# A change to a kernel

A Trainium2 kernel in raw Bass. Each change is traced through the code before it is run; then its result is given, and at the end why.

## The inputs

The reference program's inputs, by name, type and shape:

~~~text
x: float32 [16, 128, 256]
ctx_1024: float32 [16, 128, 256]
L0_xattn_w_q: float32 [256, 256]
L0_xattn_w_kv: float32 [256, 32]
L0_xattn_w_concat: float32 [256, 256]
L0_ffn_attn_nw: float32 [256]
L0_ffn_attn_nb: float32 [256]
L0_ffn_wg: float32 [256, 8]
L0_ffn_inter_w: float32 [8, 256, 1024]
L0_ffn_inter_b: float32 [8, 1024]
L0_ffn_output_w: float32 [8, 1024, 256]
L0_ffn_output_b: float32 [8, 256]
L0_ffn_res_inter_w: float32 [256, 1024]
L0_ffn_res_inter_b: float32 [1024]
L0_ffn_res_output_w: float32 [1024, 256]
L0_ffn_res_output_b: float32 [256]
L0_ffn_res_coef: float32 [256, 2]
~~~

## The kernel

This version passes the check below. Parts that the changes do not touch are left out, as marked.

~~~python
import concourse.bass as bass
from concourse import mybir
from contextlib import ExitStack
def xattn_moe_ffn_kernel(nc, x, ctx, w_q, w_kv, w_c, nw, nb, wg, inter_w, inter_b, output_w, output_b,
                         res_inter_w, res_inter_b, res_output_w, res_output_b, res_coef, out):
    f32 = mybir.dt.float32
    bf16 = mybir.dt.bfloat16
    u32 = mybir.dt.uint32
    ALU = mybir.AluOpType
    ACT = mybir.ActivationFunctionType
    AX = mybir.AxisListType.X
    P = 128
    NBATCH, L, D = x.shape
    S = NBATCH * L
    DH = w_kv.shape[1] // 2
    NH = D // DH
    E, _, F = inter_w.shape
    KC = D // P
    FC = F // P
    T = 2
    UT = T * P
    U = S // UT
    CAP = -(-S // E)
# ... lines 24 to 31 stand in the diff
    HG = NH // 4
    C2 = FC // 2
    NAO = 3
    NPS = 8
    SETS = 4
    SCALE = float(DH) ** -0.5
    ROW = D + 2
    R_RES, R_NW, R_NB = E * FC, E * FC + FC, E * FC + FC + KC
    NVEC = R_NB + KC
# ... lines 41 to 69 stand in the diff
        for b in range(T):
            add(own + 1.9 * (4 * b + 3 + 2) + 0.4, "o", u, b)
        add(own + 19.0, "oT", u)
# ... lines 73 to 96 stand in the diff
            for q in range(4):
# ... lines 98 to 104 stand in the diff
            return stack.enter_context(nc.sbuf_tensor(name, shape, dt))
        ident = sb("ident", [P, P], f32)
        tri = sb("tri", [P, P], bf16)
        ones = sb("ones", [P, P], bf16)
        past = sb("past", [P, NBATCH], f32)
        tokid = sb("tokid", [P, NBATCH], f32)
        desc = sb("desc", [P, T, E], f32)
        zrow = sb("zrow", [P, 2 * T, ROW], f32)
        mhalf = sb("mhalf", [P, T, 2], f32)
        vrow = sb("vrow", [NVEC, P], f32)
        vecT = sb("vecT", [P, NVEC], f32)
        resb = sb("resb", [P, D], f32)
        rbias = sb("rbias", [P, D], f32)
        xs = sb("xs", [P, NBATCH, D], f32)
        stats = sb("stats", [P, NBATCH, 6], f32)
        mv1 = sb("mv1", [P, NBATCH, 2], f32)
        va1 = sb("va1", [P, NBATCH], f32)
        rs1 = sb("rs1", [P, NBATCH], f32)
# ... lines 123 to 130 left out
        ao = sb("ao", [P, NAO, KC, UT], f32)
        h = sb("h", [P, 2, FC, UT], f32)
        yrow = sb("yrow", [P, 2, T, D], f32)
        ytmp = sb("ytmp", [P, T, D], f32)
        w1r = sb("w1r", [P, KC, F], f32)
        w2r = sb("w2r", [P, FC, D], f32)
        w1e = [sb(f"w1e{i}", [P, KC, F], f32) for i in range(2)]
        w2e = [sb(f"w2e{i}", [P, FC, D], f32) for i in range(2)]
        wg_raw = sb("wg_raw", [P, KC, NG], f32)
# ... lines 140 to 142 left out
        gkey = sb("gkey", [P, T, E], f32)
        gkm = sb("gkm", [P, T], f32)
        onehot = sb("onehot", [P, T, E], bf16)
        running = sb("running", [P, NBATCH + 1, E], bf16)
# ... lines 147 to 149 left out
        gloc = sb("gloc", [P, T, E], f32)
# ... lines 151 to 153 left out
        gs1 = sb("gs1", [P, T], f32)
        gw = sb("gw", [P, T], f32)
        att = ex.enter_context(ExitStack())
        ctxs = sb("ctxs", [P, 2, T, D], f32, att)
# ... lines 158 to 175 stand in the diff
        o_rows = sb("o_rows", [P, T, D], f32, att)
        oT_s = sb("oT", [P, KC, UT], f32, att)
        att.close()
        w1e += [sb(f"w1e{i}", [P, KC, F], f32) for i in range(2, SETS)]
        w2e += [sb(f"w2e{i}", [P, FC, D], f32) for i in range(2, SETS)]
        drow = sb("drow", [P, E, T, ROW], f32)
        rowid = sb("rowid", [P, E, T], u32)
        outb = sb("outb", [P, E, D], f32)
        def weights(n):
            return (w1r, w2r) if n < U else (w1e[(n - U) % SETS], w2e[(n - U) % SETS])
        def two(a):
            return a[:, :].rearrange("p (k t) -> p k t", k=KC)
        mbank = [ex.enter_context(nc.psum_tensor(f"mbank{i}", [P, 512], f32)) for i in range(2)]
        sbank = [ex.enter_context(nc.psum_tensor(f"sbank{i}", [P, 512], f32)) for i in range(2)]
        ubank = [ex.enter_context(nc.psum_tensor(f"ubank{i}", [P, 2, UT], f32)) for i in range(2)]
        pbank = [ex.enter_context(nc.psum_tensor(f"pbank{i}", [P, NH, 32], f32)) for i in range(2)]
        sems = {}
        def sem(name):
            if name not in sems:
                sems[name] = ex.enter_context(nc.semaphore(name))
            return sems[name]
        RING = {"m": mbank, "s": sbank, "u": ubank, "p": pbank}
        FREED = {
            "vec": ("vec_ready", lambda: 1),
            "ctxT": ("ctx_copied", lambda u: u + 1), "xT": ("x_copied", lambda u: u + 1),
            "q": ("q_resid", lambda u: u + 1), "kv": ("kv_copied", lambda u: u + 1),
            "vt": ("v_ready", lambda u: u + 1), "M": ("m_split", lambda u: u + 1),
            "oT": ("oT_copied", lambda u: u + 1), "proj": ("x1_ready", lambda u: u + 1),
            "cT": ("ao_ready", lambda n: n + 1), "lg": ("gate_read", lambda u: u + 1),
            "loc": ("loc_read", lambda u: u + 1), "down": ("down_read", lambda n, t: T * n + t + 1),
            "A": ("a_read", lambda u, g: G * u + g + 1), "B": ("b_exp", lambda u, g: G * u + g + 1),
            "up": ("gelu_done", lambda n, c: 2 * (C2 * n + c + 1)),
# ... lines 208 to 214 stand in the diff
            if kind == "core":
                return [("m", "cT") + k]
            if kind == "ein":
                return [("m", "cT", U + k[0])]
            if kind == "gate":
                return [("m", "lg") + k]
            if kind == "down":
                return [("m", "down") + k[:2]] if k[2] == 0 else []
            if kind in ("A", "B"):
                return [("s", kind) + k]
            if kind == "up":
                return [("u", "up") + k]
            if kind == "PV":
                return [("p", "PV", k[0], k[1] // HG)] if k[1] % HG == 0 else []
            return []
        place, before_it, held = {}, {}, {ring: [] for ring in RING}
        for step in plan:
            for ring, *key in uses(*step):
                key, line = tuple(key), held[ring]
                place[key] = RING[ring][len(line) % 2]
                before_it[key] = line[-2] if len(line) >= 2 else None
                line.append(key)
        block = ex.enter_context(nc.Block())
        @block.sync
        def _(sp):
            def small():
                sp.dma_start(xs[:, 0:T, :], x_v[0]).then_inc(sem("x_in0"), 16)
                sp.dma_start(ctxs[:, 0, :, :], ctx_v[0]).then_inc(sem("ctx_in0"), 16)
                sp.wait_ge(sem("wkv_zero"), 1)
                for part in range(2):
# ... lines 245 to 280 stand in the diff
                    sp.wait_ge(sem("down_done"), T * (U + e - SETS + 1))
                w1, w2 = weights(U + e if e >= 0 else 0)
                src1 = res_inter_w if e < 0 else inter_w[e]
                src2 = res_output_w if e < 0 else output_w[e]
                came = sem("wr_in" if e < 0 else f"we_in{e % SETS}")
                sp.dma_start(w1[:, :, :], src1.rearrange("(k p) f -> p k f", p=P)).then_inc(came, 16)
# ... lines 287 to 314 stand in the diff
                        sp.wait_ge(sem(f"disp_in{r}"), 16 * T * U // 2)
                sp.dma_start(drow[:, e, :, :], disp[e * CAP:(e + 1) * CAP, :].rearrange("(t p) d -> p t d", p=P))\
                  .then_inc(sem(f"drow_in{e}"), 16)
                sp.dma_start(outb[:, e, :], output_b[e].partition_broadcast(P)).then_inc(sem(f"outb_in{e}"), 16)
            def down(n, t, q):
                if n < U and q == 3:
                    sp.wait_ge(sem("down_read"), T * n + t + 1)
# ... lines 322 to 328 stand in the diff
                    calls[step[0]](*step[1:])
        @block.gpsimd
        def _(pool):
            done = [0]
            def own(ins):
                done[0] += 1
                ins.then_inc(sem("pool_step"), 1)
                pool.wait_ge(sem("pool_step"), done[0])
            def small():
                own(pool.memset(ident[:, :], 0.0))
                pool.affine_select(out=ident[:, :], in_=ident[:, :], compare_op=ALU.not_equal, fill=1.0, base=0,
                                   pattern=[[-1, P]], channel_multiplier=1).then_inc(sem("ident_ready"), 1)
                own(pool.memset(mhalf[:, :, :], -0.5))
                own(pool.memset(tri[:, :], 1.0))
                pool.affine_select(out=tri[:, :], in_=tri[:, :], compare_op=ALU.is_gt, fill=0.0, base=0,
                                   pattern=[[1, P]], channel_multiplier=-1).then_inc(sem("route_const"), 1)
                pool.memset(ones[:, :], 1.0).then_inc(sem("route_const"), 1)
                pool.memset(running[:, 0, :], 0.0).then_inc(sem("route_const"), 1)
                pool.iota(past[:, :], [[P, NBATCH]], base=E * CAP, channel_multiplier=1,
                          allow_small_or_imprecise_dtypes=True).then_inc(sem("route_const"), 1)
                own(pool.iota(tokid[:, :], [[P, NBATCH]], base=0, channel_multiplier=1,
                              allow_small_or_imprecise_dtypes=True))
                pool.iota(desc[:, :, :], [[0, T], [-1, E]], base=E, channel_multiplier=0,
                          allow_small_or_imprecise_dtypes=True).then_inc(sem("route_const"), 1)
                pool.memset(zrow[:, :, 0:D], 0.0).then_inc(sem("zrow_ready"), 1)
                pool.iota(zrow[:, :, D], [[P, 2 * T]], base=S, channel_multiplier=1,
                          allow_small_or_imprecise_dtypes=True).then_inc(sem("zrow_ready"), 1)
                pool.memset(zrow[:, :, D + 1], 0.0).then_inc(sem("zrow_ready"), 1)
# ... lines 357 to 366 stand in the diff
                                             ALU.subtract, ALU.mult)
# ... lines 368 to 379 stand in the diff
                pool.tensor_tensor(yy[:, c, :], va2[:, c, :], mhalf[:, :, :], ALU.pow).then_inc(sem("ln2_pow"), 1)
            def residual(u):
                c = slice(T * u, T * u + T)
# ... lines 383 to 385 left out
                pool.tensor_copy(core[:, u % 2, :, D], tokid[:, c]).then_inc(sem("tokid_ready"), 1)
                pool.tensor_scalar(oneplus[:, c], yy[:, c, 0], 1.0, None, ALU.add)
                own(pool.tensor_tensor(mrs[:, c], yy[:, c, 0], mv2[:, c, 0], ALU.mult))
                pool.wait_ge(sem("core_ready"), u + 1)
                for i in range(T * u, T * u + T):
                    own(pool.tensor_scalar(xs[:, i, :], xs[:, i, :], oneplus[:, i:i + 1], mrs[:, i:i + 1],
                                           ALU.mult, ALU.subtract))
            def combine(u):
                pool.wait_ge(sem("slot_ready"), u + 1)
                pool.wait_ge(sem("tokid_ready"), u + 1)
                if u == 0:
                    pool.wait_ge(sem("disp_zero"), 16 * (E // 2))
                    pool.wait_ge(sem("resb_in"), 16)
                for t in range(T):
                    i = T * u + t
                    pool.indirect_dma_start(out=disp[:, :], in_=core[:, u % 2, t, :], in_offset=None,
                                            out_offset=bass.IndirectOffsetOnAxis(ap=slot[:, i:i + 1], axis=0))\
                        .then_inc(sem(f"disp_in{u % 2}"), 16)
                for i in range(T * u, T * u + T):
                    own(pool.tensor_scalar(rbias[:, :], resb[:, :], coef0[:, i:i + 1], None, ALU.mult))
                    pool.tensor_tensor(xs[:, i, :], xs[:, i, :], rbias[:, :], ALU.add).then_inc(sem("xs_ready"), 1)
                    pool.wait_ge(sem("xs_ready"), i + 1)
            def down(n, t, q):
                e = n - U
                if e < 0 or q < 3:
                    return
                if e == 0 and t == 0:
                    pool.wait_ge(sem("acc_out"), 16 * (NBATCH + 1))
# ... lines 414 to 420 left out
            def end():
                for t in range(T):
                    pool.wait_ge(sem(f"y_out{t}"), 16 * E)
            calls = {"small": small, "ln1": ln1, "xn": norm_x, "kv": k_parts, "ln2": ln2, "core": residual,
                     "gw": combine, "down": down, "end": end}
            for step in plan:
                if step[0] in calls:
                    calls[step[0]](*step[1:])
        @block.tensor
        def _(pe):
            def claim(*key):
# ... lines 432 to 435 left out
                return place[key]
            def transposes(dst, src, done):
                for kc in range(KC):
                    for t in range(T):
                        o = kc * UT + t * P
                        last = nc.tensor.transpose(dst[:, o:o + P], src[:, t, kc * P:(kc + 1) * P], ident[:, :])
                last.then_inc(sem(done), 1)
            def product(dst, w, v):
                for kc in range(len(w)):
                    last = nc.tensor.matmul(dst, w[kc], v[kc], start=(kc == 0), stop=(kc == len(w) - 1))
# ... lines 446 to 452 stand in the diff
                nc.tensor.transpose(b[:, 0:NVEC], vrow[0:NVEC, :], ident[0:NVEC, 0:NVEC]).then_inc(sem("vec_done"), 1)
            def tr_ctx(u):
                pe.wait_ge(sem("ident_ready"), 1)
                pe.wait_ge(sem(f"ctx_in{u % 2}"), 16 * (u // 2 + 1))
                transposes(claim("ctxT", u), ctxs[:, u % 2, :, :], "ctxT_done")
            def tr_x(u):
                pe.wait_ge(sem("xn_ready"), u + 1)
                transposes(claim("xT", u), xn, "xT_done")
            def kv(u):
                if u == 0:
                    pe.wait_ge(sem("wkv_in"), 32)
                b = claim("kv", u)
                pe.wait_ge(sem("ctx_copied"), u + 1)
# ... lines 466 to 472 stand in the diff
                    last = product(b[:, m * UT:(m + 1) * UT], chunks(wq, slice(m * P, (m + 1) * P)), chunks(xT))
                last.then_inc(sem("q_done"), 1)
            def vt(u):
                b = claim("vt", u)
                pe.wait_ge(sem("kv_copied"), u + 1)
                for t in range(T):
                    last = nc.tensor.transpose(b[:, 32 * t:32 * t + 32], kv32[32:64, t * P:(t + 1) * P],
                                               ident[32:64, 32:64])
                last.then_inc(sem("v_done"), 1)
# ... lines 482 to 488 stand in the diff
                                            kstack[0:KS, r, bs], start=True, stop=True)
                last.then_inc(sem("a_done"), 1)
# ... lines 491 to 501 stand in the diff
                    .then_inc(sem("b_done"), 1)
            def weigh(u, g):
                k, t = G * u + g, g // HG
                if g % HG == 0:
                    claim("PV", u, t)
                b = place["PV", u, t]
                if g == 0:
                    pe.wait_ge(sem("v_ready"), u + 1)
                pe.wait_ge(sem("b_exp"), k + 1)
                for i in range(4):
                    last = nc.tensor.matmul(b[:, 4 * (g % HG) + i, 0:DH + 1], p32[:, k % NPS, i, :],
                                            v32[:, u % 2, t, :], start=True, stop=True)
                last.then_inc(sem("pv_done"), 1)
            def oT(u):
                b = claim("oT", u)
                pe.wait_ge(sem("o_ready"), T * (u + 1))
                transposes(b, o_rows, "oT_done")
            def proj(u):
# ... lines 520 to 523 left out
                for t in range(T):
                    last = product(b[:, t * D:(t + 1) * D], chunks(oT_s, slice(t * P, (t + 1) * P)), chunks(wc))
                last.then_inc(sem("proj_done"), 1)
            def cT(u):
                b = claim("cT", u)
                pe.wait_ge(sem("core_ready"), u + 1)
                transposes(b, core[:, u % 2, :, 0:D], "cT_done")
# ... lines 531 to 539 left out
            def loc(u):
# ... lines 541 to 544 left out
                for t in range(T):
                    o = b[:, t * E:(t + 1) * E]
# ... lines 547 to 549 left out
            def ein(e):
                b = claim("cT", U + e)
                pe.wait_ge(sem(f"drow_in{e}"), 16)
                transposes(b, drow[:, e, :, 0:D], "cT_done")
            def up(n, c):
                w1 = weights(n)[0]
                if c == 0:
# ... lines 557 to 559 left out
                    if n >= U:
                        e = n - U
                        pe.wait_ge(sem(f"we_in{e % SETS}"), 32 * (e // SETS + 1))
                b = claim("up", n, c)
# ... lines 564 to 567 left out
            def down(n, t, q):
                w2 = weights(n)[1]
                if q == 0:
                    claim("down", n, t)
                    pe.wait_ge(sem("gelu_done"), FC * (n + 1))
                b = place["down", n, t]
                for f in (2 * q, 2 * q + 1):
                    last = nc.tensor.matmul(b[:, 0:D], h[:, n % 2, f, t * P:(t + 1) * P], w2[:, f, :],
# ... lines 576 to 582 stand in the diff
                if step[0] in calls:
                    calls[step[0]](*step[1:])
        @block.scalar
# ... lines 586 to 591 stand in the diff
                    act.wait_ge(sem("kv_done"), u)
                copy(ctxT[:, :, :], two(place["ctxT", u])).then_inc(sem("ctx_copied"), 1)
            def x_copy(u):
                act.wait_ge(sem("xT_done"), u + 1)
                if u >= 1:
                    act.wait_ge(sem("q_done"), u)
                copy(xT[:, :, :], two(place["xT", u])).then_inc(sem("x_copied"), 1)
            def kv_copy(u):
                act.wait_ge(sem("kv_done"), u + 1)
                if u >= 1:
                    act.wait_ge(sem("k_parts"), u)
                    act.wait_ge(sem("v_done"), u)
# ... lines 604 to 616 stand in the diff
                act.wait_ge(sem("b_done"), k + 1)
                if k >= NPS:
                    act.wait_ge(sem("pv_done"), k - NPS + 1)
                nc.scalar.activation(p32[:, k % NPS, :, :], place["B", u, g][:, :].rearrange("p (h t) -> p h t", h=4),
                                     ACT.Exp, scale=SCALE).then_inc(sem("b_exp"), 1)
            def oT(u):
# ... lines 623 to 625 left out
                copy(oT_s[:, :, :], two(place["oT", u])).then_inc(sem("oT_copied"), 1)
            def affine(n):
# ... lines 628 to 630 left out
                if n >= NAO:
                    act.wait_ge(sem("up_done"), C2 * (n - NAO + 1))
                    act.wait_ge(sem("lg_done"), min(n - NAO + 1, U))
                for kc in range(KC):
                    ins = nc.scalar.activation(ao[:, n % NAO, kc, :], place["cT", n][:, kc * UT:(kc + 1) * UT],
                                               ACT.Identity, bias=vecT[:, R_NB + kc:R_NB + kc + 1],
                                               scale=vecT[:, R_NW + kc:R_NW + kc + 1])
                ins.then_inc(sem("ao_ready"), 1)
# ... lines 639 to 643 left out
            def up(n, c):
# ... lines 645 to 647 left out
                    act.wait_ge(sem("down_done"), T * (n - 1))
                for j in range(2):
                    f = 2 * c + j
# ... lines 651 to 657 stand in the diff
                    calls[step[0]](*step[1:])
        @block.vector
        def _(dve):
            V = nc.vector
            done = [0]
            def own(ins):
                done[0] += 1
                ins.then_inc(sem("dve_step"), 1)
                return done[0]
            def after(n):
                dve.wait_ge(sem("dve_step"), n)
            def small():
                V.memset(wkv[:, :, DH:32], 0.0)
                V.memset(wkv[:, :, 32 + DH:64], 0.0).then_inc(sem("wkv_zero"), 1)
                own(V.memset(v32[:, :, :, DH:DH + 1], 1.0))
                own(V.memset(kstack[KS:KS + 2, :, :], 1.0))
            def vectors():
                dve.wait_ge(sem("vec_done"), 1)
                V.tensor_copy(vecT[:, :], place["vec",][:, 0:NVEC]).then_inc(sem("vec_ready"), 1)
            def norm_stats(mv, u):
                for i in range(T * u, T * u + T):
                    n = own(V.bn_stats(stats[:, i, :], xs[:, i, :]))
                after(n)
                for i in range(T * u, T * u + T):
                    n = own(V.bn_aggr(mv[:, i, :], stats[:, i, :]))
                after(n)
            def ln1(u):
                c = slice(T * u, T * u + T)
# ... lines 686 to 700 stand in the diff
                if u >= 2:
                    dve.wait_ge(sem("pv_done"), G * (u - 1))
                V.tensor_copy(v32[:, u % 2, :, 0:DH], place["vt", u][:, 0:32 * T]
                              .rearrange("p (t d) -> p t d", t=T)[:, :, 0:DH]).then_inc(sem("v_ready"), 1)
            def score_max(u, g):
# ... lines 706 to 712 stand in the diff
                V.scalar_tensor_tensor(out=nmax[:, 1, :], in0=place["M", u][0:T * NH, 0:P], scalar=-1.0,
                                       in1=nmax[:, 0, :], op0=ALU.mult, op1=ALU.subtract).then_inc(sem("m_split"), 1)
            def o(u, b):
                bank = place["PV", u, b]
                dve.wait_ge(sem("pv_done"), G * u + HG * (b + 1))
                if u >= 1 and b == 0:
                    dve.wait_ge(sem("oT_done"), u)
                after(own(V.reciprocal(o_rec[:, b, :], bank[:, :, DH])))
                V.tensor_tensor(o_rows[:, b, :].rearrange("p (h d) -> p h d", d=DH), bank[:, :, 0:DH],
                                o_rec[:, b, :].unsqueeze(2).broadcast_to([P, NH, DH]), ALU.mult)\
                    .then_inc(sem("o_ready"), 1)
            def proj(u):
                c = slice(T * u, T * u + T)
                dve.wait_ge(sem("proj_done"), u + 1)
                V.tensor_tensor(xs[:, c, :], xs[:, c, :], place["proj", u][:, :].rearrange("p (t d) -> p t d", t=T),
                                ALU.add).then_inc(sem("x1_ready"), 1)
            def ln2(u):
# ... lines 730 to 733 left out
                V.tensor_scalar(va2[:, c, 1], mv2[:, c, 1], 1.0 + 1e-12, 1e-17, ALU.mult, ALU.add)\
                    .then_inc(sem("ln2_var"), 1)
            def normed(u):
# ... lines 737 to 739 left out
                for t in range(T):
                    i = T * u + t
                    ins = V.tensor_scalar(core[:, u % 2, t, 0:D], xs[:, i, :], mv2[:, i, 0:1], yy[:, i, 1:2],
                                          ALU.subtract, ALU.mult)
                ins.then_inc(sem("core_ready"), 1)
            def gate(u):
# ... lines 746 to 750 left out
                L3 = place["lg", u][:, 0:T * NG].rearrange("p (t g) -> p t g", t=T)
                d = gd[:, u % 2, :, :]
                own(V.reduce_max(gmax[:, :, 0], L3[:, :, 0:E], AX))
                after(own(V.reduce_max(gmax[:, :, 1], L3[:, :, E:NG], AX)))
                V.tensor_tensor(d[:, :, 0:E], L3[:, :, 0:E], gmax[:, :, 0:1].broadcast_to([P, T, E]), ALU.subtract)
                V.tensor_tensor(d[:, :, E:NG], L3[:, :, E:NG], gmax[:, :, 1:2].broadcast_to([P, T, 2]),
                                ALU.subtract).then_inc(sem("gate_read"), 1)
                dve.wait_ge(sem("gate_read"), u + 1)
                after(own(V.scalar_tensor_tensor(out=gkey[:, :, :], in0=d[:, :, 0:E], scalar=0.0, in1=desc[:, :, :],
                                                 op0=ALU.is_ge, op1=ALU.mult)))
# ... lines 761 to 769 left out
                after(own(V.tensor_scalar(gbase[:, :], gkm[:, :], -float(CAP), float(E * CAP), ALU.mult, ALU.add)))
                own(V.tensor_tensor(gbase[:, :], gbase[:, :], past[:, i:i + T], ALU.subtract))
            def place_rows(u):
# ... lines 773 to 775 left out
                b = place["loc", u][:, 0:T * E].rearrange("p (t e) -> p t e", t=T)
                V.tensor_tensor(gloc[:, :, :], b, onehot[:, :, :], ALU.mult).then_inc(sem("loc_read"), 1)
                dve.wait_ge(sem("loc_read"), u + 1)
                after(own(V.reduce_sum(gl[:, :], gloc[:, :, :], AX)))
                own(V.tensor_scalar(gkeep[:, u % 2, :], gl[:, :], float(CAP), None, ALU.is_lt))
                after(own(V.tensor_tensor(gs0[:, :], gbase[:, :], gl[:, :], ALU.add)))
                after(own(V.tensor_tensor(gs1[:, :], gs0[:, :], gkeep[:, u % 2, :], ALU.mult)))
                own(V.tensor_tensor(slot[:, i:i + T], gs1[:, :], past[:, i:i + T], ALU.add))
            def gate_weight(u):
                i = T * u
                dve.wait_ge(sem("gate_exp"), u + 1)
                own(V.reduce_sum(gsum[:, :, 0], ge[:, :, 0:E], AX))
                after(own(V.reduce_sum(gsum[:, :, 1], ge[:, :, E:NG], AX)))
                after(own(V.reciprocal(grec[:, :, :], gsum[:, :, :])))
                own(V.tensor_tensor(coef0[:, i:i + T], ge[:, :, E], grec[:, :, 1], ALU.mult))
                n = own(V.tensor_tensor(gw[:, :], ge[:, :, E + 1], grec[:, :, 1], ALU.mult))
                V.tensor_tensor(gs0[:, :], grec[:, :, 0], gkeep[:, u % 2, :], ALU.mult).then_inc(sem("ge_read"), 1)
                after(n)
                dve.wait_ge(sem("ge_read"), u + 1)
                V.tensor_tensor(core[:, u % 2, :, D + 1], gw[:, :], gs0[:, :], ALU.mult).then_inc(sem("slot_ready"), 1)
            def rowids(e):
                dve.wait_ge(sem(f"drow_in{e}"), 16)
                V.tensor_copy(rowid[:, e, :], drow[:, e, :, D]).then_inc(sem("rowid_ready"), 1)
            def down(n, t, q):
# ... lines 800 to 802 left out
                b = place["down", n, t][:, 0:D]
                if n < U:
                    i = T * n + t
                    dve.wait_ge(sem("xs_ready"), i + 1)
                    V.scalar_tensor_tensor(out=xs[:, i, :], in0=b, scalar=coef0[:, i:i + 1], in1=xs[:, i, :],
                                           op0=ALU.mult, op1=ALU.add).then_inc(sem("down_read"), 1)
                else:
                    e = n - U
                    if t == 0:
                        dve.wait_ge(sem(f"outb_in{e}"), 16)
                    V.tensor_tensor(ytmp[:, t, :], b, outb[:, e, :], ALU.add).then_inc(sem("down_read"), 1)
                    dve.wait_ge(sem("down_read"), T * n + t + 1)
                    if e >= 2:
# ... lines 816 to 822 stand in the diff
                if step[0] in calls:
                    calls[step[0]](*step[1:])
_INS = ['x', 'ctx_1024', 'L0_xattn_w_q', 'L0_xattn_w_kv', 'L0_xattn_w_concat', 'L0_ffn_attn_nw', 'L0_ffn_attn_nb',
        'L0_ffn_wg', 'L0_ffn_inter_w', 'L0_ffn_inter_b', 'L0_ffn_output_w', 'L0_ffn_output_b', 'L0_ffn_res_inter_w',
        'L0_ffn_res_inter_b', 'L0_ffn_res_output_w', 'L0_ffn_res_output_b', 'L0_ffn_res_coef']
def kernel(**inputs):
# ... lines 829 to 834 left out
    for name in _INS:
        a = _np.ascontiguousarray(inputs[name])
        arrays[f"in_{name}"] = a
        args.append(nc.dram_tensor(f"in_{name}", a.shape, _mybir.dt.from_np(a.dtype), kind="ExternalInput").ap())
    nb, l, d = inputs['x'].shape
    args.append(nc.dram_tensor("out_rows", (nb * l + 512, d), _mybir.dt.float32, kind="ExternalOutput").ap())
# ... lines 841 to 843 left out
~~~

## The check

Each version is built for the chip and then run in the instruction-level simulator with its race detector on. The run must end, and the outputs must be finite and agree with the reference within bounds. A version can fail by a data race, a semaphore race, a deadlock, NaN or inf, wrong values, a read of memory that it has not written, or a refusal by the build. The simulator fills memory that was never written with NaN and refuses most reads of bytes that still belong to an earlier tile. The race detector takes semaphore waits and drains, with what follows from them, as order. Queue order serves between TensorE's matmuls and transposes, except in the row-tile case below; on another engine it does not order a compute instruction's write after an earlier compute instruction's read, whatever the distance. It also counts as data races, when nothing orders them, two engines on one PSUM bank and 32-partition quadrant, reads included; two matmuls from different row tiles of one tiling mode into one bank and quadrant; and two Pool instructions in which different Q7 cores both read or both write the same 16 partitions, the cores being counted from each operand's start partition. A wait on an engine's compute instruction covers its earlier compute instructions. Most reads of SBUF or PSUM bytes last written under another tensor's name are refused, padding included.

## Change 1, to the kernel above

~~~diff
--- before.py
+++ after.py
@@ -24,8 +24,6 @@
     assert CAP == UT and L == P and KC == 2
     N = U + E
     REP = 6
-    QPART = (0, 0, 0, 1, 1, 2)
-    KPART = (0, 1, 2, 0, 1, 0)
     KS = REP * DH
     NG = E + 2
     G = 4 * T
@@ -41,29 +39,35 @@
     x_v = x.rearrange("(u t) p d -> u p t d", t=T)
     ctx_v = ctx.rearrange("(u t) p d -> u p t d", t=T)
     out_v = out.rearrange("(b p) d -> b p d", p=P)
-    dram_q = nc.dram_tensor("dram_q", [2, 3, D, UT], bf16).ap()
+    dram_q = nc.dram_tensor("dram_q", [2, REP, P, KC * UT], bf16).ap()
+    dram_k = nc.dram_tensor("dram_k", [2, REP, DH, UT], bf16).ap()
     disp = nc.dram_tensor("dispatched", [E * CAP + S, ROW], f32).ap()
     PERIOD = 32.0
+    OWN = [0.0, 15.0, 36.0, 64.0]
+    while len(OWN) < U + 3:
+        OWN.append(OWN[-1] + PERIOD)
     steps = []
     def add(time, *step):
         steps.append((time, len(steps), step))
     add(-200, "small")
+    add(-60, "late")
+    add(-33, "vec")
     for u in range(U):
-        own = PERIOD * u
-        front = own - 2 * PERIOD if u != 1 else -30.0 - 24.0
-        if u >= 1:
-            add(front - PERIOD - 4, "load", u)
-        add(front + 10, "ln1", u)
-        add(front + 11, "xn", u)
-        add(front + 23.0, "ctxT", u)
-        add(front + 23.4, "xT", u)
-        add(front + 23.8, "kv", u)
-        add(front + 24.8, "q", u)
-        add(front + 27.0, "vt", u)
-        add(front + 28.5, "stack", u)
+        own = OWN[u]
+        if u >= 2:
+            add(own - 76, "load", u)
+        add(own - 54, "ln1", u)
+        add(own - 53, "xn", u)
+        add(own - 41.0, "ctxT", u)
+        add(own - 40.6, "xT", u)
+        add(own - 40.2, "kv", u)
+        add(own - 38.5, "q", u)
+        add(own - 37.0, "qrest", u)
+        add(own - 36.4, "vt", u)
+        add(max(own - 35.5, OWN[u - 2] + 14.6 if u >= 2 else -100), "stack", u)
         for g, phase in enumerate((16.0, 16.1, 18.0, 18.1, 19.8, 21.0, 21.5, 22.0)):
-            add(own - PERIOD + phase, "A", u, g)
-        add(own - PERIOD + 26.1, "M", u)
+            add(own - 32.0 + phase, "A", u, g)
+        add(own - 7.1, "M", u)
         for g in range(G):
             add(own + 1.9 * g, "B", u, g)
             add(own + 1.9 * (g + 2) + 0.3, "PV", u, g)
@@ -73,24 +77,24 @@
         add(own + 20.0, "proj", u)
         add(own + 20.4, "ln2", u)
         add(own + 25.0, "core", u)
-        add(own + 27.0, "gate", u)
+        add(own + 26.5, "gate", u)
         add(own + 31.0, "loc", u)
         add(own + PERIOD + 15.0 if u + 1 < U else own + 31.1, "gw", u)
-        mlp = own + PERIOD
         for c, phase in enumerate((17.6, 19.1, 20.9, 27.1)):
-            add(mlp + phase, "up", u, c)
-        mlp += PERIOD
+            add(OWN[u + 1] + phase, "up", u, c)
         for t in range(T):
             for q in range(4):
-                add(mlp + 1.9 * (4 * t + q) + 0.6, "down", u, t, q)
-    add(-180, "wload", -1)
-    add(2 * PERIOD, "wload", 0)
-    add(3 * PERIOD, "wload", 1)
-    add(U * PERIOD + 0.1, "wload", 2)
-    add(U * PERIOD + 0.2, "wload", 3)
+                add(OWN[u + 2] + 1.9 * (4 * t + q) + 0.6, "down", u, t, q)
+    for b in range(E // 2):
+        add((-30.0, -29.0, -0.5, -0.4)[b], "zero", b)
+    add(0.5, "wload", -1)
+    add(OWN[3] + 16.0, "wload", 0)
+    add(OWN[4] + 16.0, "wload", 1)
+    add(OWN[U - 1] + 31.3, "wload", 2)
+    add(OWN[U - 1] + 31.4, "wload", 3)
     for e in range(E):
-        own = (U + 1) * PERIOD + 16.0 * (e + 1)
-        add((U + 1) * PERIOD + 8.3 if e == 0 else own - 8.0, "ein", e)
+        own = OWN[U + 1] + 16.0 * (e + 1)
+        add(OWN[U + 1] + 8.3 if e == 0 else own - 8.0, "ein", e)
         for c, phase in enumerate((0.0, 4.0, 8.0, 12.0)):
             add(own + phase, "up", U + e, c)
         for t in range(T):
@@ -98,7 +102,7 @@
                 add(own + 16.0 + 1.0 + 8.0 * t + 0.1 * q, "down", U + e, t, q)
         if e + SETS < E:
             add(own + 16.0 + 12.5, "wload", e + SETS)
-    add((U + E + 4) * PERIOD, "end")
+    add(1e6, "end")
     plan = [step for _, _, step in sorted(steps)]
     with ExitStack() as ex:
         def sb(name, shape, dt, stack=ex):
@@ -158,18 +162,19 @@
         xn = sb("xn", [P, T, D], f32, att)
         ctxT = sb("ctxT", [P, KC, UT], f32, att)
         xT = sb("xT", [P, KC, UT], f32, att)
+        wq_raw = sb("wq_raw", [P, KC, D], f32, att)
         wq = sb("wq", [P, KC, D], f32, att)
         wkv = sb("wkv", [P, KC, 64], f32, att)
         wc = sb("wc", [P, KC, D], f32, att)
         qres = sb("qres", [P, KC, UT], f32, att)
-        qpart = sb("qpart", [P, 3, KC, UT], bf16, att)
+        qpart = sb("qpart", [P, 2, 3, KC, UT], bf16, att)
         kv32 = sb("kv32", [64, UT], f32, att)
         kres = sb("kres", [DH, UT], f32, att)
-        kpart = sb("kpart", [DH, 3, UT], bf16, att)
+        kpart = sb("kpart", [DH, 2, REP, UT], bf16, att)
         v32 = sb("v32", [P, 2, T, DH + 1], f32, att)
         qstack = sb("qstack", [KS + 2, 2, NH, UT], bf16, att)
         kstack = sb("kstack", [KS + 2, 2, UT], bf16, att)
-        smax = sb("smax", [P, T * NH], f32, att)
+        smax = sb("smax", [P, NH, T], f32, att)
         nmax = sb("nmax", [T * NH, 2, P], bf16, att)
         p32 = sb("p32", [P, NPS, 4, P], f32, att)
         o_rec = sb("o_rec", [P, T, NH], f32, att)
@@ -208,7 +213,7 @@
             "PV": ("o_ready", lambda u, b: T * u + b + 1),
         }
         def uses(kind, *k):
-            if kind == "small":
+            if kind == "vec":
                 return [("m", "vec")]
             if kind in ("ctxT", "xT", "q", "kv", "vt", "M", "oT", "proj", "loc"):
                 return [("m", kind) + k]
@@ -245,36 +250,34 @@
                     sp.dma_start(wkv[:, :, 32 * part:32 * part + DH],
                                  w_kv[:, part * DH:(part + 1) * DH].rearrange("(k p) n -> p k n", p=P))\
                       .then_inc(sem("wkv_in"), 16)
-                sp.dma_start(wq[:, :, :], w_q.rearrange("(k p) n -> p k n", p=P)).then_inc(sem("wq_in"), 16)
+                sp.dma_start(wq_raw[:, :, :], w_q.rearrange("(k p) n -> p k n", p=P)).then_inc(sem("wq_in"), 16)
                 sp.dma_start(xs[:, T:2 * T, :], x_v[1]).then_inc(sem("x_in1"), 16)
                 sp.dma_start(ctxs[:, 1, :, :], ctx_v[1]).then_inc(sem("ctx_in1"), 16)
+            def late():
                 sp.dma_start(vrow[0:R_RES, :], inter_b.rearrange("e (c p) -> (e c) p", p=P)).then_inc(sem("vec_in"), 16)
                 sp.dma_start(vrow[R_RES:R_NW, :], res_inter_b.rearrange("(c p) -> c p", p=P))\
                   .then_inc(sem("vec_in"), 16)
                 sp.dma_start(vrow[R_NW:R_NB, :], nw.rearrange("(c p) -> c p", p=P)).then_inc(sem("vec_in"), 16)
                 sp.dma_start(vrow[R_NB:NVEC, :], nb.rearrange("(c p) -> c p", p=P)).then_inc(sem("vec_in"), 16)
-            def late():
                 sp.dma_start(wc[:, :, :], w_c.rearrange("(k p) n -> p k n", p=P)).then_inc(sem("wc_in"), 16)
                 sp.dma_start(wg_raw[:, :, 0:E], wg.rearrange("(k p) n -> p k n", p=P)).then_inc(sem("wg_in"), 16)
                 sp.dma_start(wg_raw[:, :, E:NG], res_coef.rearrange("(k p) n -> p k n", p=P))\
                   .then_inc(sem("wg_in"), 16)
                 sp.dma_start(resb[:, :], res_output_b.partition_broadcast(P)).then_inc(sem("resb_in"), 16)
-                sp.wait_ge(sem("zrow_ready"), 3)
-                for b in range(E // 2):
-                    sp.dma_start(disp[b * 2 * CAP:(b + 1) * 2 * CAP, :].rearrange("(t p) d -> p t d", p=P),
-                                 zrow[:, :, :]).then_inc(sem("disp_zero"), 16)
-                sp.dma_start(out[S:S + 2 * CAP, :].rearrange("(t p) d -> p t d", p=P), zrow[:, :, 0:D])\
-                  .then_inc(sem("acc_out"), 16)
+            def zero(b):
+                if b == 0:
+                    sp.wait_ge(sem("zrow_ready"), 3)
+                sp.dma_start(disp[b * 2 * CAP:(b + 1) * 2 * CAP, :].rearrange("(t p) d -> p t d", p=P),
+                             zrow[:, :, :]).then_inc(sem("disp_zero"), 16)
+                if b + 1 == E // 2:
+                    sp.dma_start(out[S:S + 2 * CAP, :].rearrange("(t p) d -> p t d", p=P), zrow[:, :, 0:D])\
+                      .then_inc(sem("acc_out"), 16)
             def load(u):
-                if u == 1:
-                    return
                 sp.wait_ge(sem("ln1_var"), u - 1)
                 sp.dma_start(xs[:, T * u:T * u + T, :], x_v[u]).then_inc(sem(f"x_in{u % 2}"), 16)
                 sp.wait_ge(sem("ctxT_done"), u - 1)
                 sp.dma_start(ctxs[:, u % 2, :, :], ctx_v[u]).then_inc(sem(f"ctx_in{u % 2}"), 16)
             def wload(e):
-                if e < 0:
-                    late()
                 if e == 2:
                     sp.wait_ge(sem("x1_ready"), U)
                 if e >= SETS:
@@ -287,28 +290,28 @@
                 sp.dma_start(w2[:, :, :], src2.rearrange("(c p) d -> p c d", p=P)).then_inc(came, 16)
             def stack(u):
                 r = u % 2
-                sp.wait_ge(sem("q_parts"), u + 1)
-                if u >= 2:
-                    sp.wait_ge(sem(f"stack_in{r}"), 12 * 16 * (u // 2))
-                sp.dma_start(dram_q[r].rearrange("a (m p) t -> p a m t", p=P), qpart[:, :, :, :])\
-                  .then_inc(sem("q_spill"), 16)
                 sp.wait_ge(sem("k_parts"), u + 1)
                 if u >= 2:
+                    sp.wait_ge(sem(f"stack_in{r}"), 2 * 16 * (u // 2))
+                sp.dma_start(dram_k[r].rearrange("a d t -> d a t"), kpart[:, r, :, :]).then_inc(sem(f"k_spill{r}"), 16)
+                sp.wait_ge(sem("q_parts"), u + 1)
+                row = 0
+                for parts in (3, 2, 1):
+                    sp.dma_start(dram_q[r, row:row + parts].rearrange("a p c -> p a c"),
+                                 qpart[:, r, 0:parts, :, :].rearrange("p a m t -> p a (m t)")).then_inc(sem(f"q_spill{r}"), 16)
+                    row += parts
+                if u >= 2:
                     sp.wait_ge(sem("b_done"), G * (u - 1))
-                for i, part in enumerate(KPART):
-                    sp.dma_start(kstack[i * DH:(i + 1) * DH, r, :], kpart[:, part, :])\
-                      .then_inc(sem(f"stack_in{r}"), 16)
-                sp.wait_ge(sem("q_spill"), 16 * (u + 1))
-                for i, part in enumerate(QPART):
-                    sp.dma_start(qstack[i * DH:(i + 1) * DH, r, :, :],
-                                 dram_q[r, part].rearrange("(h d) t -> d h t", d=DH))\
-                      .then_inc(sem(f"stack_in{r}"), 16)
+                sp.wait_ge(sem(f"k_spill{r}"), 16 * (u // 2 + 1))
+                sp.dma_start(kstack[0:KS, r, :], dram_k[r].rearrange("a d t -> (a d) t")).then_inc(sem(f"stack_in{r}"), 16)
+                sp.wait_ge(sem(f"q_spill{r}"), 3 * 16 * (u // 2 + 1))
+                sp.dma_start(qstack[0:KS, r, :, :].rearrange("r h t -> r (h t)"),
+                             dram_q[r].rearrange("a (d h) c -> (a d) (h c)", d=DH)).then_inc(sem(f"stack_in{r}"), 16)
             def maxima(u):
                 sp.wait_ge(sem("m_split"), u + 1)
-                for b in range(T):
-                    for part in range(2):
-                        sp.dma_start(qstack[KS + part:KS + part + 1, u % 2, :, b * P:(b + 1) * P],
-                                     nmax[b * NH:(b + 1) * NH, part, :]).then_inc(sem(f"m_in{u % 2}"), 16)
+                for part in range(2):
+                    sp.dma_start(qstack[KS + part:KS + part + 1, u % 2, :, :].rearrange("o h (b p) -> o (h b) p", p=P),
+                                 nmax[:, part, :]).then_inc(sem(f"m_in{u % 2}"), 16)
             def expert_in(e):
                 if e == 0:
                     for r in range(2):
@@ -322,7 +325,7 @@
                     sp.dma_start(out_v[T * n + t], xs[:, T * n + t, :]).then_inc(sem("acc_out"), 16)
             def end():
                 sp.wait_ge(sem("acc_out"), 16 * (NBATCH + 1))
-            calls = {"small": small, "load": load, "wload": wload, "stack": stack, "M": maxima, "ein": expert_in,
+            calls = {"small": small, "late": late, "zero": zero, "load": load, "wload": wload, "stack": stack, "M": maxima, "ein": expert_in,
                      "down": down, "end": end}
             for step in plan:
                 if step[0] in calls:
@@ -357,10 +360,12 @@
             def ln1(u):
                 c = slice(T * u, T * u + T)
                 pool.wait_ge(sem("ln1_var"), u + 1)
-                own(pool.tensor_tensor(rs1[:, c], va1[:, c], mhalf[:, :, 0], ALU.pow))
+                pool.tensor_tensor(rs1[:, c], va1[:, c], mhalf[:, :, 0], ALU.pow).then_inc(sem("ln1_rs"), 1)
+                pool.wait_ge(sem("ln1_rs"), u + 1)
             def norm_x(u):
-                if u >= 1:
-                    pool.wait_ge(sem("xT_done"), u)
+                if u == 0:
+                    return
+                pool.wait_ge(sem("xT_done"), u)
                 for t in range(T):
                     i = T * u + t
                     ins = pool.tensor_scalar(xn[:, t, :], xs[:, i, :], mv1[:, i, 0:1], rs1[:, i:i + 1],
@@ -368,12 +373,13 @@
                 ins.then_inc(sem("xn_ready"), 1)
             def k_parts(u):
                 pool.wait_ge(sem("kv_copied"), u + 1)
-                if u >= 1:
-                    pool.wait_ge(sem(f"stack_in{(u - 1) % 2}"), 12 * 16 * ((u - 1) // 2 + 1))
-                own(pool.tensor_copy(kpart[:, 0, :], kv32[0:DH, :]))
-                own(pool.tensor_tensor(kres[:, :], kv32[0:DH, :], kpart[:, 0, :], ALU.subtract))
-                own(pool.tensor_copy(kpart[:, 1, :], kres[:, :]))
-                pool.tensor_tensor(kpart[:, 2, :], kres[:, :], kpart[:, 1, :], ALU.subtract).then_inc(sem("k_parts"), 1)
+                if u >= 2:
+                    pool.wait_ge(sem(f"k_spill{u % 2}"), 16 * (u // 2))
+                k = kpart[:, u % 2, :, :]
+                own(pool.tensor_copy(k[:, 0:3, :], kv32[0:DH, :].unsqueeze(1).broadcast_to([DH, 3, UT])))
+                own(pool.tensor_tensor(kres[:, :], kv32[0:DH, :], k[:, 0, :], ALU.subtract))
+                own(pool.tensor_copy(k[:, 3:5, :], kres[:, :].unsqueeze(1).broadcast_to([DH, 2, UT])))
+                pool.tensor_tensor(k[:, 5, :], kres[:, :], k[:, 3, :], ALU.subtract).then_inc(sem("k_parts"), 1)
             def ln2(u):
                 c = slice(T * u, T * u + T)
                 pool.wait_ge(sem("ln2_var"), u + 1)
@@ -446,7 +452,7 @@
                 return last
             def chunks(a, cols=slice(None)):
                 return [a[:, kc, cols] for kc in range(KC)]
-            def small():
+            def vectors():
                 pe.wait_ge(sem("ident_ready"), 1)
                 pe.wait_ge(sem("vec_in"), 64)
                 b = claim("vec")
@@ -466,7 +472,7 @@
                 product(b[0:64, 0:UT], chunks(wkv), chunks(ctxT)).then_inc(sem("kv_done"), 1)
             def q(u):
                 if u == 0:
-                    pe.wait_ge(sem("wq_in"), 16)
+                    pe.wait_ge(sem("wq_ready"), KC)
                 b = claim("q", u)
                 pe.wait_ge(sem("x_copied"), u + 1)
                 for m in range(KC):
@@ -482,7 +488,7 @@
             def score_max(u, g):
                 r, bs = u % 2, slice((g // HG) * P, (g // HG + 1) * P)
                 if g == 0:
-                    pe.wait_ge(sem(f"stack_in{r}"), 12 * 16 * (u // 2 + 1))
+                    pe.wait_ge(sem(f"stack_in{r}"), 2 * 16 * (u // 2 + 1))
                 b = claim("A", u, g)
                 for i in range(4):
                     last = nc.tensor.matmul(b[:, i * P:(i + 1) * P], qstack[0:KS, r, 4 * (g % HG) + i, bs],
@@ -491,11 +497,11 @@
             def max_rows(u):
                 b = claim("M", u)
                 pe.wait_ge(sem("a_read"), G * (u + 1))
-                nc.tensor.transpose(b[0:T * NH, 0:P], smax[:, :], ident[:, :]).then_inc(sem("m_done"), 1)
+                nc.tensor.transpose(b[0:T * NH, 0:P], smax[:, :, :].rearrange("p h b -> p (h b)"), ident[:, :]).then_inc(sem("m_done"), 1)
             def scores_T(u, g):
                 r, bs = u % 2, slice((g // HG) * P, (g // HG + 1) * P)
                 if g == 0:
-                    pe.wait_ge(sem(f"m_in{r}"), 4 * 16 * (u // 2 + 1))
+                    pe.wait_ge(sem(f"m_in{r}"), 2 * 16 * (u // 2 + 1))
                 b = claim("B", u, g)
                 hs = 4 * (g % HG)
                 nc.tensor.matmul(b[:, :], kstack[:, r, bs], qstack[:, r, hs:hs + 4, bs], start=True, stop=True)\
@@ -576,7 +582,7 @@
                                             start=(f == 0), stop=(f == FC - 1))
                 if q == 3:
                     last.then_inc(sem("down_done"), 1)
-            calls = {"small": small, "ctxT": tr_ctx, "xT": tr_x, "kv": kv, "q": q, "vt": vt, "A": score_max,
+            calls = {"vec": vectors, "ctxT": tr_ctx, "xT": tr_x, "kv": kv, "q": q, "vt": vt, "A": score_max,
                      "M": max_rows, "B": scores_T, "PV": weigh, "oT": oT, "proj": proj, "core": cT, "gate": lg,
                      "loc": loc, "ein": ein, "up": up, "down": down}
             for step in plan:
@@ -586,6 +592,11 @@
         def _(act):
             def copy(dst, src, scale=1.0):
                 return nc.scalar.activation(dst, src, ACT.Copy, scale=scale)
+            def small():
+                act.wait_ge(sem("wq_in"), 16)
+                for kc in range(KC):
+                    copy(wq[:, kc, :].rearrange("p (m d h) -> p m d h", m=KC, d=DH),
+                         wq_raw[:, kc, :].rearrange("p (h m d) -> p m d h", m=KC, d=DH)).then_inc(sem("wq_ready"), 1)
             def ctx_copy(u):
                 act.wait_ge(sem("ctxT_done"), u + 1)
                 if u >= 1:
@@ -604,13 +615,13 @@
                 copy(kv32[:, :], place["kv", u][0:64, 0:UT]).then_inc(sem("kv_copied"), 1)
             def q_first(u):
                 act.wait_ge(sem("q_done"), u + 1)
-                if u >= 1:
-                    act.wait_ge(sem("q_spill"), 16 * u)
-                copy(qpart[:, 0, :, :], two(place["q", u])).then_inc(sem("q_hi"), 1)
+                if u >= 2:
+                    act.wait_ge(sem(f"q_spill{u % 2}"), 3 * 16 * (u // 2))
+                copy(qpart[:, u % 2, 0, :, :], two(place["q", u])).then_inc(sem("q_hi"), 1)
             def max_rows(u):
                 act.wait_ge(sem("m_done"), u + 1)
                 if u >= 1:
-                    act.wait_ge(sem(f"m_in{(u - 1) % 2}"), 4 * 16 * ((u - 1) // 2 + 1))
+                    act.wait_ge(sem(f"m_in{(u - 1) % 2}"), 2 * 16 * ((u - 1) // 2 + 1))
                 copy(nmax[:, 0, :], place["M", u][0:T * NH, 0:P], -1.0).then_inc(sem("m_hi"), 1)
             def scores_T(u, g):
                 k = G * u + g
@@ -651,7 +662,7 @@
                     col = (R_RES if n < U else (n - U) * FC) + f
                     nc.scalar.activation(h[:, n % 2, f, :], place["up", n, c][:, j, :], ACT.Gelu_apprx_tanh,
                                          bias=vecT[:, col:col + 1]).then_inc(sem("gelu_done"), 1)
-            calls = {"ctxT": ctx_copy, "xT": x_copy, "kv": kv_copy, "q": q_first, "M": max_rows, "B": scores_T,
+            calls = {"small": small, "ctxT": ctx_copy, "xT": x_copy, "kv": kv_copy, "q": q_first, "M": max_rows, "B": scores_T,
                      "oT": oT, "core": affine, "ein": lambda e: affine(U + e), "gw": gate_exp, "up": up}
             for step in plan:
                 if step[0] in calls:
@@ -686,15 +697,22 @@
                 dve.wait_ge(sem(f"x_in{u % 2}"), 16 * (u // 2 + 1))
                 norm_stats(mv1, u)
                 V.tensor_scalar(va1[:, c], mv1[:, c, 1], 1e-5, None, ALU.add).then_inc(sem("ln1_var"), 1)
-                if u == 0:
-                    vectors()
+            def norm_x(u):
+                if u >= 1:
+                    return
+                dve.wait_ge(sem("ln1_rs"), u + 1)
+                for t in range(T):
+                    ins = V.tensor_scalar(xn[:, t, :], xs[:, t, :], mv1[:, t, 0:1], rs1[:, t:t + 1],
+                                          ALU.subtract, ALU.mult)
+                ins.then_inc(sem("xn_ready"), 1)
             def q_rest(u):
                 dve.wait_ge(sem("q_hi"), u + 1)
-                V.tensor_tensor(qres[:, :, :], two(place["q", u]), qpart[:, 0, :, :], ALU.subtract)\
+                part = qpart[:, u % 2, :, :, :]
+                V.tensor_tensor(qres[:, :, :], two(place["q", u]), part[:, 0, :, :], ALU.subtract)\
                     .then_inc(sem("q_resid"), 1)
                 dve.wait_ge(sem("q_resid"), u + 1)
-                after(own(V.tensor_copy(qpart[:, 1, :, :], qres[:, :, :])))
-                V.tensor_tensor(qpart[:, 2, :, :], qres[:, :, :], qpart[:, 1, :, :], ALU.subtract)\
+                after(own(V.tensor_copy(part[:, 1, :, :], qres[:, :, :])))
+                V.tensor_tensor(part[:, 2, :, :], qres[:, :, :], part[:, 1, :, :], ALU.subtract)\
                     .then_inc(sem("q_parts"), 1)
             def vt(u):
                 dve.wait_ge(sem("v_done"), u + 1)
@@ -706,7 +724,8 @@
                 if u >= 1 and g == 0:
                     dve.wait_ge(sem("m_done"), u)
                 dve.wait_ge(sem("a_done"), G * u + g + 1)
-                V.reduce_max(smax[:, 4 * g:4 * g + 4], place["A", u, g][:, :].rearrange("p (h t) -> p h t", h=4), AX)\
+                hs = 4 * (g % HG)
+                V.reduce_max(smax[:, hs:hs + 4, g // HG], place["A", u, g][:, :].rearrange("p (h t) -> p h t", h=4), AX)\
                     .then_inc(sem("a_read"), 1)
             def max_rows(u):
                 dve.wait_ge(sem("m_hi"), u + 1)
@@ -816,7 +835,7 @@
                         dve.wait_ge(sem(f"y_out{t}"), 16 * (e - 1))
                     V.tensor_scalar(yrow[:, e % 2, t, :], ytmp[:, t, :], drow[:, e, t, D + 1:ROW], None, ALU.mult)\
                         .then_inc(sem("y_ready"), 1)
-            calls = {"small": small, "ln1": ln1, "q": q_rest, "vt": vt, "A": score_max, "M": max_rows, "o": o,
+            calls = {"small": small, "vec": vectors, "ln1": ln1, "xn": norm_x, "qrest": q_rest, "vt": vt, "A": score_max, "M": max_rows, "o": o,
                      "proj": proj, "ln2": ln2, "core": normed, "gate": gate, "loc": place_rows, "gw": gate_weight,
                      "ein": rowids, "down": down}
             for step in plan:
~~~

### Trace

1. The diff, hunk by hunk.
   - Constants: `QPART`/`KPART` go.
   - Plan: `dram_q` becomes `[2, REP, P, KC*UT]` and `dram_k` is new. `OWN = [0, 15, 36, 64, ...]` replaces the uniform `PERIOD * u`. The times of load, ln1, q, qrest, vt, stack, A, M, gate, up, down, zero, wload, ein and end move, among others.
   - SBUF: `wq_raw` is new, `qpart` is doubled, `kpart` becomes `[DH, 2, REP, UT]`, `smax` becomes `[P, NH, T]`.
   - `uses`: the "vec" bank claim moves from "small" to its own step.
   - Sync queue: `late`, `zero`, `stack` and `maxima` are rewritten, with semaphores `k_spill{r}`, `q_spill{r}`, `stack_in{r}` (2 DMAs) and `m_in{r}` (2 DMAs).
   - Pool: `ln1_rs` is new, `norm_x` skips u=0, `k_parts` writes six rows.
   - TensorE: `vectors`, `wq_ready`, new wait counts.
   - ScalarE: `small` permutes `wq`; the waits of `q_first` and `max_rows` change.
   - VectorE: `norm_x` for u=0, `q_rest` on slots, `smax` indexing, "vec" and "qrest" steps.

2. Sizes. `pbank` is `[P, NH, 32]` in one 2 KiB bank, and `KC == 2` gives D=256; taking NH=16 fills that bank, so DH=16, KS=96, HG=4 and G=8. UT=256. The zero list has four times, so E=8 fits it, and CAP == UT makes U = E = 8. The down loop takes q in 0..3 with `f in (2 * q, 2 * q + 1)` and stops at `f == FC - 1`, so FC=8 and C2=4, matching the four up phases.

3. Does the permuted q land in the right head? The new `wq` column is m*128 + d*8 + h, taken from the old (2h+m)*16 + d. The product for m puts d*8+h on partitions. The read `"a (d h) c -> (a d) (h c)"` yields column h*512 + m*256 + t = (2h+m)*256 + t, which is head 2h+m. The spill order `(3, 2, 1)` gives q parts 0,1,2,0,1,0; k rows are 0,0,0,1,1,2. The same six products as before result. Closed.

4. Do the maxima match? `smax[:, hs:hs + 4, g // HG]` flattens to row h*2+b after the transpose. The destination `"o h (b p) -> o (h b) p"` takes rows in that order. Two DMAs of 16 give the `2 * 16 * (u // 2 + 1)` waits. Closed.

5. Spill slots. `k_parts(2)` waits `k_spill0` ≥ 16 and `q_first(2)` waits `q_spill0` ≥ 48, both from stack(0). `dram_q[0]` is rewritten only after `stack_in0` ≥ 32. The increments of u+2 come behind waits of u on every path. Closed.

6. Is `qres` overwritten too early, now that `q_first(1)` no longer waits for spill 0? `V.tensor_tensor(part[:, 2, ...])` of u=0 reads `qres`, and q_rest(1) writes it. The vt(0) copy follows on VectorE and raises `v_ready`. The m ring runs ctxT0, xT0, kv0, q0, vt0, vec, ctxT1, so ctxT1 has vt0 as its predecessor two back, which `FREED` maps to `v_ready`. The body of `claim` is left out, but that table is its only printed purpose. From there the chain runs xT1, q_done, `q_hi`, which q_rest(1) waits on. Closed, subject to that body.

7. `xn_ready` now has two incrementing engines. Pool's first comes after `pool.wait_ge(sem("xT_done"), u)` with u=1, and TensorE raises `xT_done` after its own wait for `xn_ready` ≥ 1. Ordered. VectorE reads `rs1` after `ln1_rs` ≥ 1. Closed.

8. `wq_raw` is read by ScalarE after `wq_in` ≥ 16. The two copies bring `wq_ready` to 2 = KC, and q(0) waits for 2. The source has three free dimensions. Space grows by 2048 + 3072 + 4608 bytes in the attention stack; the listed large tensors leave wide room below 208 KiB. Closed.

9. Plan order now decides deadlock, because every queue walks the same sorted plan. Front part:
   - stack(0) at -35.5 follows qrest(0) at -37.
   - stack(2) at max(0.5, 14.6) = 14.6 follows B(0,7) at 13.3.
   - stack(3) at 29.6 follows B(1,7) at 28.3.
   - load(2) at -40 follows ctxT(0) at -41; load(3) at -12 follows ctxT(1) at -26.
   - late at -60 precedes vec at -33.

   No inversion here.

10. Gate part. gw(0) is at 47, now behind gate(1) at 41.5 and loc(1) at 46. `core` and `gkeep` are indexed by `u % 2`, and gate(2) at 62.5 follows gw(1) at 62. The waits in `gate` and `gate_exp` are left out, so nothing is concluded from them.

11. MLP part: can a down come before the last up of its own unit? The lines are `add(OWN[u + 1] + phase, "up", u, c)` with phases 17.6, 19.1, 20.9, 27.1, and `add(OWN[u + 2] + 1.9 * (4 * t + q) + 0.6, "down", u, t, q)`.
    - u=0, with OWN[1]=15 and OWN[2]=36: ups at 32.6, 34.1, 35.9, 42.1; the first down at 36.6. The down (0,0,0) sorts before up (0,3).
    - u=1, with 36 and 64: last up 63.1, first down 64.6. In order.
    - u=2, with 64 and 96: last up 91.1, first down 96.6. In order, and so for every later unit, 32 apart.

    In the old plan the gap was 32 for every unit, so 27.1 always came before 32.6.

12. Does that inversion block? TensorE's `down` does, for q == 0, `pe.wait_ge(sem("gelu_done"), FC * (n + 1))`, which is 8 for n=0. `gelu_done` rises only in ScalarE's `up`, by one for each j in range(2): up(0,0), up(0,1) and up(0,2) bring it to 6. The last two increments belong to up(0,3). ScalarE's `up` reads `place["up", n, c]`, the output of TensorE's up(0,3), which sits behind the blocked down(0,0,0) in TensorE's own queue. The exact ScalarE wait is left out, but even if ScalarE did not wait there, it would read a bank not yet computed. The counter `up_done` does exist: `affine` waits on it at C2 per unit.

13. Could TensorE pass the wait? The Trainium skill's TensorE page states that its queue reorders only LDWEIGHTS ahead of matmuls and that matmuls stay in program order. The skipped-ahead up(0,3) matmuls are not available before the wait. The cycle is down(0,0,0) → gelu 7 and 8 → up(0,3) → down(0,0,0). It depends on no DMA timing.

14. Ranking. No race or illegal operand was found in the rewritten attention front. The riskiest data access, `qres`, is ordered through `v_ready`. The hang in steps 11 and 12 is met on every schedule, as soon as unit 0 reaches its down projection. The forecast is a deadlock: TensorE stops at `gelu_done` ≥ 8 with the count at 6.

Verdict before the run: it deadlocks (chance of passing: 3 in 100).

### Result

The version deadlocked.

~~~text
DeadlockException: Deadlock detected!
simulate(): machine quiescent with 42 timeline(s) still parked — deadlock:
  core 0 I-108: parked on SemWait { wait: SyncWait { sync_type: semaphore, id: 123, ant_name: Some("m_split"), wait_mode: sem_ge_imm, wait_value: Some(2), wait_reg: None }, receive_overhead_ns: 0 }
  core 0 I-2800: parked on SemWait { wait: SyncWait { sync_type: semaphore, id: 128, ant_name: Some("b_done"), wait_mode: sem_ge_imm, wait_value: Some(2), wait_reg: None }, receive_overhead_ns: 8 }
  core 0 I-3476: parked on SemWait { wait: SyncWait { sync_type: semaphore, id: 185, ant_name: Some("pv_done"), wait_mode: sem_ge_imm, wait_value: Some(8), wait_reg: None }, receive_overhead_ns: 7 }
[cut]
~~~

## Trying a fix

VectorE is parked on `pv_done` ≥ 8: `vt(2)` sorts at -0.4 and waits `G * (u - 1)`, but PV(0,7) sorts at 17.4. Its missing `a_read` for A(1,2) blocks B(0,1), so ScalarE waits `b_done` ≥ 2 and sync `m_split` ≥ 2; the rest is cut. The close `OWN` starts cause it; `vt(3)`, 27.6 against 32.4, repeats it. Unit 0's downs also precede up(0,3), and "lg" at 41.5 claims down(0,0)'s bank before its read at 42.3, itself before "gw" at 47. Left-out core and gate waits likely need the older "gw" order. The repair tried here sorts producers first: "vt" after PV, "gw" before the next core, down(0) into gaps of the m ring, up(0,3) before it. Times suffice; `OWN` stays.

~~~diff
--- before.py
+++ after.py
@@ -64,5 +64,5 @@
         add(own - 38.5, "q", u)
         add(own - 37.0, "qrest", u)
-        add(own - 36.4, "vt", u)
+        add(max(own - 36.4, OWN[u - 2] + 17.6 if u >= 2 else -100), "vt", u)
         add(max(own - 35.5, OWN[u - 2] + 14.6 if u >= 2 else -100), "stack", u)
         for g, phase in enumerate((16.0, 16.1, 18.0, 18.1, 19.8, 21.0, 21.5, 22.0)):
@@ -80,10 +80,11 @@
         add(own + 26.5, "gate", u)
         add(own + 31.0, "loc", u)
-        add(own + PERIOD + 15.0 if u + 1 < U else own + 31.1, "gw", u)
+        add(max(own + 31.1, OWN[u + 1] + 15.0) if u + 1 < U else own + 31.1, "gw", u)
+        mlp = max(OWN[u + 2], own + 41.0)
         for c, phase in enumerate((17.6, 19.1, 20.9, 27.1)):
-            add(OWN[u + 1] + phase, "up", u, c)
+            add(min(OWN[u + 1] + phase, mlp + 0.5), "up", u, c)
         for t in range(T):
             for q in range(4):
-                add(OWN[u + 2] + 1.9 * (4 * t + q) + 0.6, "down", u, t, q)
+                add(mlp + 1.9 * (4 * t + q) + 0.6, "down", u, t, q)
     for b in range(E // 2):
         add((-30.0, -29.0, -0.5, -0.4)[b], "zero", b)
~~~

`vt(2)` and `vt(3)` now sort at 17.6 and 32.6, behind PV at 17.4 and 32.4 and before the next kv. Unit 0's downs span 41.6 to 47.3 and 49.2 to 54.9; only loc(1) claims an m bank inside, and up(0,3) sorts at 41.5. No slot or count changes. The risk is a left-out wait or a race in the rewritten front that the deadlock hid; every printed wait checked now looks backwards in the plan. Chance of passing: 77 in 100.

The patched version passed the check.

The pass confirms that the four edits together suffice; none was run alone, nor was the patched version run on a chip. "Unit 0's downs also precede up(0,3)" is too wide: only its first three did, at 36.6, 38.5 and 40.4. The "gw" edit rests partly on a guess at left-out waits. The fault is cured; vt(2), vt(3) and unit 0's downs give up their early places.

## Why change 1 failed

The rule is queue order: all engines walk one sorted plan, VectorE's queue is strict FIFO and matmuls keep program order, as the Trainium skill's PSUM page states. A wait that sorts ahead of its last increment hangs when that increment depends, through any chain, on a step that stands later in the waiting engine's own queue. Here PV(0,7) needs B(0,1), which needs VectorE's read of A(1,2), behind vt(2). Before the change vt(2) stood at 27 and vt(3) at 59, after the last PV steps of units 0 and 1 at 17.4 and 49.4. A chip would hang too (not run).

The trace in hindsight. The outcome was reached by a wrong cause: steps 11 and 12 decided it, and the run stopped earlier.

Step 9, "No inversion here", is false: its list leaves out vt(2) and vt(3), which both sort before the PV steps that they wait for.

Step 14, "TensorE stops at `gelu_done` ≥ 8 with the count at 6", is false for this run: `b_done` stayed below 2, so unit 0's ups at 32.6 and later were not reached.

The down inversion is a real second fault by the code, though not run on its own. The patched version lacks it: up(0,3) sorts at 41.5 and unit 0's first down at 41.6.

Steps 6 and 12 leaned on left-out lines. The patched version leaves the front order of units 0 and 1 as it was and passed the race detector, which bears out what step 6 concludes on `qres`; the results do not settle the exact form of the ScalarE wait that step 12 leaves open.

To carry over. When step times in a shared plan are moved, compare each wait, for data or for the reuse of a buffer, with the plan time of its last increment, even where the wait's own lines are unchanged. Where the wait sorts first, follow what queues behind it on the same engine, through the bank ring too, and see whether the increment needs any of it.
